# A change to a kernel

A Trainium2 kernel in Tile. Each change is traced through the code before it is run; then its result is given, and at the end why.

## The inputs

From the reference program:

~~~python
kernel_name = 'mk_adj_resnorm_d4_adj_128_9e183b'
~~~

The reference program's inputs, by name, type and shape:

~~~text
x: float32 [2708, 128]
adj: float32 [2708, 2708]
L0_gnn_W1: float32 [128, 128]
L0_gnn_b1: float32 [128]
L0_gnn_W2: float32 [128, 128]
L0_gnn_b2: float32 [128]
L1_gnn_W: float32 [128, 128]
L1_gnn_a: float32 [1, 256]
L2_gnn_W: float32 [128, 128]
L2_gnn_b: float32 [128]
L3_gnn_W: float32 [128, 256]
L3_gnn_b: float32 [128]
~~~

## The kernel

This version passes the check below. Parts that the changes do not touch are left out, as marked.

~~~python
from contextlib import ExitStack
import concourse.bass as bass
import concourse.tile as tile
from concourse import mybir
from concourse.masks import make_identity
from concourse._compat import with_exitstack
F32 = mybir.dt.float32
U32 = mybir.dt.uint32
I32 = mybir.dt.int32
BF16 = mybir.dt.bfloat16
AF = mybir.ActivationFunctionType
ALU = mybir.AluOpType
AX = mybir.AxisListType
P = 128
CW = 512
RES = 6
TOPK = 4
BJ = 62
KC = 126
# ... lines 20 to 25 left out
class Due:
    def __init__(self):
        self.n, self.work = 0, []
    def at(self, n, f, *args):
        self.work.append((n, len(self.work), f, args))
        self.work.sort(key=lambda w: w[:2])
# ... lines 32 to 56 left out
):
    nc = tc.nc
    N, D = x.shape
    assert D == P
    T = (N + P - 1) // P
# ... lines 62 to 64 left out
    C = len(starts)
    assert N - starts[-1] <= CW
    FULL = N // P
    LAST = N - FULL * P
    S = T - RES
    NB = (N + BJ - 1) // BJ
    NCH = NB // CH
    NQ = NB // 2
    assert NB == NCH * CH == NQ * 2 and NCH >= 8 and 2 * NCH <= 32 and NB * 2 <= P
    HALF = N // 2
    pw = [min(P, N - t * P) for t in range(T)]
# ... lines 76 to 82 left out
    chunk_tiles = [range(a // P, (a + w + P - 1) // P) for a, w in zip(starts, cw)]
    const = ctx.enter_context(tc.tile_pool(name="const", bufs=1))
    big = ctx.enter_context(tc.tile_pool(name="big", bufs=1))
    stream = ctx.enter_context(tc.tile_pool(name="stream", bufs=3))
    small = ctx.enter_context(tc.tile_pool(name="small", bufs=3))
    psum = ExitStack()
    acc_pool = psum.enter_context(tc.tile_pool(name="acc", bufs=6, space=bass.MemoryType.PSUM))
    mis_pool = psum.enter_context(tc.tile_pool(name="mis", bufs=2, space=bass.MemoryType.PSUM))
    dram = ctx.enter_context(tc.tile_pool(name="dram", bufs=1, space=bass.MemoryType.DRAM))
    def acc_tile():
        return acc_pool.tile([P, CW], F32, tag="acc", name="acc")
    def mis_tile():
        return mis_pool.tile([P, CW], F32, tag="mis", name="mis")
# ... lines 96 to 98 left out
    for _ in range(3):
        strip = stream.tile([P, N], F32, tag="strip", name="strip")
        nc.gpsimd.memset(strip, 0.0)
    xs = big.tile([P, T, D], F32, tag="xs", name="xs")
    if LAST:
        nc.gpsimd.memset(xs[:, FULL, :], 0.0)
    def load_x(ts):
        t0, t1 = ts[0], min(ts[-1] + 1, FULL)
        nc.sync.dma_start(xs[:, t0:t1, :], x[t0 * P : t1 * P, :].rearrange("(t p) d -> p t d", p=P))
        if t1 <= ts[-1]:
            nc.sync.dma_start(xs[:LAST, FULL, :], x[FULL * P :, :])
    ident = const.tile([P, P], F32, tag="ident", name="ident")
# ... lines 111 to 118 left out
        return load_const(bass.AP(tensor=src.tensor, offset=src.offset, ap=[[0, P], [1, cols]]), cols, name)
    hT = big.tile([P, N], F32, tag="hT", name="hT")
# ... lines 121 to 128 left out
        s = pool.tile([P, 4, CW], F32, tag="strip", name="part")
# ... lines 130 to 134 left out
    def spread(rows, engine=None):
        for g in range(1, GROUPS):
            (engine or nc.scalar.copy)(rows[few(g)], rows[few(0)])
    def by_panels(weights, done, tick=None, ready=(), first=None, behind=None):
        ready = list(ready)
        accs = {}
        def product(c, i, src, w):
            lhsT = weights(i)[few(c) if i == FULL else slice(None)]
            start = c not in accs
            if start:
                accs[c] = acc_tile()
            stop = tick is None and i == (FULL if c % GROUPS == 0 else FULL - 1)
            nc.tensor.matmul(accs[c][: lhsT.shape[-1], :w], lhsT=lhsT, rhs=src, start=start, stop=stop)
        for c in range(C):
            w = cw[c]
            for i in [*(first if first and c == 0 else range(FULL)), *([FULL] if c % GROUPS == 0 else [])]:
# ... lines 151 to 157 left out
                if i < S:
                    if i % 4 == 0:
                        if ready:
                            part = ready.pop(0)
                        elif behind is not None:
                            with tc.issue_after(behind):
                                part = load_panel(i // 4, c)
                            behind = None
                        else:
                            part = load_panel(i // 4, c)
# ... lines 168 to 196 left out
        t0, t1 = ts[0], ts[-1] + 1
# ... lines 198 to 200 left out
    def add_bias(b):
        nc.vector.tensor_add(xs, xs, b[:, None, :].to_broadcast([P, T, D]))
    def normalize(ts, xs):
        t0, t1 = ts[0], ts[-1] + 1
# ... lines 205 to 215 left out
    def linear(t, wgt):
        po = mis_tile()
        nc.tensor.matmul(po[: pw[t], :D], lhsT=hT[:, t * P : t * P + pw[t]], rhs=wgt, start=True, stop=True)
        return po
    deg = const.tile([P, T], F32, tag="deg", name="deg")
# ... lines 221 to 224 left out
    att1 = ctx.enter_context(tc.tile_pool(name="att1", bufs=1))
    rr = att1.tile([P, T], F32, tag="rr", name="rr")
    cc = att1.tile([P, T], F32, tag="cc", name="cc")
    e_r = att1.tile([P, T], F32, tag="e_r", name="e_r")
    f_r = att1.tile([P, T], F32, tag="f_r", name="f_r")
    f_out = att1.tile([P, T], F32, tag="f_out", name="f_out")
    csort = att1.tile([P, NQ], F32, tag="csort", name="csort")
    g_col = att1.tile([P, NQ], F32, tag="g_col", name="g_col")
    g_inv = att1.tile([P, NQ], F32, tag="g_inv", name="g_inv")
    cnt_max = att1.tile([P, 1], F32, tag="cnt_max", name="cnt_max")
    flag = att1.tile([P, 1], I32, tag="flag", name="flag")
    slot_e = att1.tile([P, NB], F32, tag="slot_e", name="slot_e")
    slot_f = att1.tile([P, NB], F32, tag="slot_f", name="slot_f")
    row_j = att1.tile([P, NQ], U32, tag="row_j", name="row_j")
    slot_i = [att1.tile([P, NB], U32, tag=f"slot_i{h}", name=f"slot_i{h}") for h in range(2)]
    def atile(shape, name, dt=F32):
        return att1.tile([P] + shape, dt, tag=name, name=name)
    iota_i = atile([P], "iota_i", I32)
    nc.gpsimd.iota(iota_i, pattern=[[1, P]], base=0, channel_multiplier=0)
    iota = atile([P], "iota")
    nc.vector.tensor_copy(iota, iota_i)
    node_i = atile([T], "node_i", I32)
    nc.gpsimd.iota(node_i, pattern=[[P, T]], base=0, channel_multiplier=1)
    node = atile([T], "node")
    nc.vector.tensor_copy(node, node_i)
    node_oob = atile([T], "node_oob")
    nc.vector.tensor_scalar_add(node_oob, node, -float(OOB))
    upper_b = atile([P], "upper_b", BF16)
    nc.gpsimd.memset(upper_b, 1.0)
    nc.gpsimd.affine_select(
        upper_b, upper_b, pattern=[[1, P]], compare_op=ALU.is_gt, fill=0.0, base=0, channel_multiplier=-1
    )
    not_before = atile([P], "not_before")
# ... lines 258 to 261 left out
    iota_b = atile([NB], "iota_b", BF16)
    nc.vector.tensor_copy(iota_b, iota[:, :NB])
    ones_b = atile([P], "ones_b", BF16)
    nc.vector.memset(ones_b, 1.0)
    ones_f = atile([P], "ones_f")
    nc.vector.memset(ones_f, 1.0)
    dead = atile([T], "dead")
    nc.vector.memset(dead, 0.0)
    if LAST:
        nc.vector.memset(dead[:, FULL : FULL + 1], 64.0)
        nc.vector.memset(dead[:LAST, FULL : FULL + 1], 0.0)
    after = atile([T], "after")
    for t in range(T):
# ... lines 275 to 280 stand in the diff
    sim = near_pool.tile([P, T, TOPK], F32, tag="sim", name="sim")
    y2_rows = dram.tile([N, D], F32, tag="y2_rows", name="y2_rows")
    xw_rows = dram.tile([N, D], F32, tag="xw_rows", name="xw_rows")
    with tc.tile_pool(name="knn", bufs=1) as knn:
        nsq = knn.tile([P, T], F32, tag="nsq", name="nsq")
        nsq3 = knn.tile([3, N], BF16, tag="nsq3", name="nsq3")
        ones3 = knn.tile([3, P], BF16, tag="ones3", name="ones3")
        nc.vector.memset(ones3, 1.0)
        zT = knn.tile([P, N], F32, tag="zT", name="zT")
        nc.vector.memset(nsq, 0.0)
        if LAST:
            nc.vector.memset(near[:, FULL, :], 0.0)
        zs = {}
        def make_z(ts):
            po = mis_tile()
            for k, t in enumerate(ts):
                nc.tensor.matmul(
                    po[: pw[t], k * D : (k + 1) * D], lhsT=hT[:, t * P : t * P + pw[t]], rhs=w1_sb, start=True, stop=True
                )
            for k, t in enumerate(ts):
                p = pw[t]
                z = zs[t] = knn.tile([P, D], F32, tag="z", name="z", bufs=8)
                nc.vector.scalar_tensor_tensor(
                    z[:p], po[:p, k * D : (k + 1) * D], dinv[:p, t : t + 1], b1_sb[:p], op0=ALU.mult, op1=ALU.add
                )
                nc.vector.scalar_tensor_tensor(z[:p], z[:p], 0.1, z[:p], op0=ALU.mult, op1=ALU.max)
                junk = small.tile([P, D], F32, tag="junk", name="junk")
                nc.vector.scalar_tensor_tensor(
                    junk[:p], z[:p], -1.0, z[:p], op0=ALU.mult, op1=ALU.mult, accum_out=nsq[:p, t : t + 1]
                )
        def turn_z(c, ts):
            pt = mis_tile()
            for k, t in enumerate(ts):
                nc.tensor.transpose(pt[:, k * P : k * P + pw[t]], zs[t][: pw[t]], ident[: pw[t], : pw[t]])
            nc.scalar.copy(zT[:, cols[c]], pt[:, : cw[c]])
        def split_norms(c, ts):
            t0, w = ts[0], len(ts)
            parts = small.tile([P, 4, 3], F32, tag="parts", name="parts")
            rest = small.tile([P, 4], F32, tag="rest", name="rest")
            part_b = small.tile([P, 4], BF16, tag="part_b", name="part_b")
# ... lines 321 to 327 left out
        def turn_norms(c, ts, parts):
            ps = mis_tile()
            for t in ts:
                o = t * P - starts[c]
                nc.tensor.transpose(ps[:3, o : o + pw[t]], parts[: pw[t], t - ts[0], :], ident[: pw[t], : pw[t]])
            nc.scalar.copy(nsq3[:, cols[c]], ps[:3, : cw[c]])
        accs = [acc_tile() for _ in range(C)]
        def add(c, i, src, first=False, last=False):
# ... lines 336 to 338 left out
        due = Due()
        def add_group(c, g, part, last=False):
# ... lines 341 to 361 left out
        with (
            tc.tile_pool(name="load", bufs=4) as load,
            tc.tile_pool(name="degp", bufs=2) as degp,
            tc.manual_schedule(engines={nc.tensor.engine}),
        ):
            wait = None
            for c in range(C):
# ... lines 369 to 392 left out
                dps = mis_tile()
# ... lines 394 to 400 left out
                if t0 + full < t1:
                    nc.vector.tensor_copy(deg[:LAST, t0 + full : t1], dps[:LAST, full : full + 1])
                inv_sqrt(dinv[:, t0:t1], deg[:, t0:t1])
                scale_rows(y, xs, dinv, ts)
                if c == C - 1:
                    spread(y[:, FULL, :])
                wait = (c, c, parts[c] if c < G else None, c == C - 1)
                if c == C - 2:
# ... lines 409 to 415 left out
                    b2_sb = load_rows(b2, D, "b2")
# ... lines 417 to 421 left out
            assert (C, G) == (6, 4)
# ... lines 423 to 428 left out
            for c in (2, 1, 0):
                for g in range(c + 1, C):
                    if (c, g) == (1, 4):
                        rest(4, 5, True)
                        finish(4)
                    rest(c, g, g == C - 1)
                finish(c)
            due.flush()
        wae = atile([D + 2], "wae")
        nc.vector.tensor_copy(wae[:, :D], wa_sb)
        for n, half in enumerate((1, 0)):
            junk = small.tile([P, D], F32, tag="junk", name="junk")
            nc.vector.scalar_tensor_tensor(
                junk, wa_sb, 1.0, a_sb[:, half * D : (half + 1) * D],
                op0=ALU.mult, op1=ALU.mult, accum_out=wae[:, D + n : D + n + 1],
            )
# ... lines 445 to 450 stand in the diff
            nc.vector.tensor_add(nr, nr, nsq[:, t0:t1, None].to_broadcast([P, t1 - t0, TOPK]))
            nc.vector.tensor_scalar(nr, nr, 0.0, DIST_EPS, op0=ALU.min, op1=ALU.subtract)
            nc.scalar.activation(sm, nr, AF.Ln, scale=-1.0)
            nc.scalar.activation(sm, sm, AF.Exp, scale=0.5)
            nc.scalar.activation(sm, sm, AF.Exp, scale=-0.5)
            dd = d2inv[:, t0:t1]
            nc.vector.tensor_reduce(dd, sm, AX.X, ALU.add)
            nc.vector.tensor_add(dd, dd, deg[:, t0:t1])
            nc.scalar.activation(dd, dd, AF.Ln)
            nc.scalar.activation(dd, dd, AF.Exp, scale=-0.5)
            if t1 < T:
                nc.gpsimd.tensor_mul(
                    y2[:, t0:t1, :], xs[:, t0:t1, :], d2inv[:, t0:t1, None].to_broadcast([P, t1 - t0, D])
                )
# ... lines 465 to 470 stand in the diff
                y2_rows[t0 * P : full * P, :].rearrange("(t p) d -> p t d", p=P), y2[:, t0:full, :]
            )
            if full < t1:
                ins = queue.dma_start(y2_rows[FULL * P :, :], y2[:LAST, FULL, :])
            return ins.ins
        ready = [load_panel(g, 0) for g in range(3)]
        tc.keep_in_program_order(nc.scalar.preload_act_table_set("natural_log_exp_and_others"))
        with tc.tile_pool(name="keys", bufs=3) as keys:
            for n, t in enumerate([*range(4, S), *range(4), *range(S, T)]):
                p = pw[t]
                z2 = small.tile([P, P], F32, tag="z", name="z2")
                nc.scalar.mul(z2[:, :p], zT[:, t * P : t * P + p], 2.0)
                key = keys.tile([P, N], F32, tag="key", name="key")
                pks = [acc_tile() for _ in range(C)]
# ... lines 485 to 487 left out
                if n:
                    for c in range(C):
                        norms(c)
                for c in range(C) if n else (5, 3, 2, 4, 1, 0):
                    if not n:
                        norms(c)
                    cs = cols[c]
                    nc.tensor.matmul(pks[c][:p, : cw[c]], lhsT=z2[:, :p], rhs=zT[:, cs], start=False, stop=True)
                    nc.scalar.copy(key[:p, cs], pks[c][:p, : cw[c]])
                nc.vector.max(near[:p, t, :], key[:p])
                nc.vector.max_index(where[:p, t, :], near[:p, t, :], key[:p])
                if t == T - 6:
                    weigh(range(0, T - 5))
# ... lines 501 to 506 stand in the diff
    js_pool = psum.enter_context(tc.tile_pool(name="places", bufs=1, space=bass.MemoryType.PSUM))
    rk_pool = psum.enter_context(tc.tile_pool(name="rk", bufs=1, space=bass.MemoryType.PSUM))
    wide = ctx.enter_context(tc.tile_pool(name="wide", bufs=1))
    xwe = wide.tile([P, T, D + 1], F32, tag="wide", name="xwe")
    late = ExitStack()
    got_pool = late.enter_context(tc.tile_pool(name="got", bufs=16, side="right"))
# ... lines 513 to 534 stand in the diff
            p = pw[t]
            o = t * P - starts[c]
            nc.tensor.matmul(
                acc[:, o : o + p], lhsT=near_sum[:p, t, :], rhs=ident[:p, :p], start=False, stop=(t == ts[-1])
            )
    if LAST:
        nc.gpsimd.memset(xwe[:, FULL, :], 0.0)
        nc.gpsimd.memset(cc[:, FULL:], 0.0)
    c_row = hT
    rows_m = atile([T], "rows_m")
    rows_d = atile([T], "rows_d")
    nc.vector.memset(rows_d, 0.0)
    add_bias(b2_sb)
    rk = rk_pool.tile([P, T], F32, tag="rk", name="rk")
    def norm0(ts):
        po = mis_tile()
        for k, t in enumerate(ts):
            nc.tensor.matmul(
                po[: pw[t], k * D : (k + 1) * D], lhsT=hT[:, t * P : t * P + pw[t]], rhs=w2_sb, start=True, stop=True
            )
        for k, t in enumerate(ts):
            p = pw[t]
            nc.vector.scalar_tensor_tensor(
                xs[:p, t, :], po[:p, k * D : (k + 1) * D], d2inv[:p, t : t + 1], xs[:p, t, :],
                op0=ALU.mult, op1=ALU.add,
            )
        normalize(ts, xs)
    xTs, masks = {}, {}
    def turn(c):
        pt = mis_tile()
        for t in chunk_tiles[c]:
            o = t * P - starts[c]
            nc.tensor.transpose(pt[:, o : o + pw[t]], xs[: pw[t], t, :], ident[: pw[t], : pw[t]])
        xTs[c] = sum_pool.tile([P, CW], F32, tag="xT", name="xT", bufs=3)
        nc.scalar.copy(xTs[c][:, : cw[c]], pt[:, : cw[c]])
    def find_c(c):
        pc = mis_tile()
        nc.tensor.matmul(pc[:, : cw[c]], lhsT=w_c, rhs=xTs[c][:, : cw[c]], start=True, stop=True)
        nc.scalar.copy(c_row[:, cols[c]], pc[:, : cw[c]])
        for t in chunk_tiles[c]:
            p, o = pw[t], t * P - starts[c]
            own = small.tile([P, P], F32, tag="junk", name="own")
            nc.vector.scalar_tensor_tensor(
                own[:p, :p], pc[:p, o : o + p], 1.0, ident[:p, :p], op0=ALU.mult, op1=ALU.mult,
                accum_out=cc[:p, t : t + 1],
            )
    def times_w(c, t):
        p, o = pw[t], t * P - starts[c]
        po = mis_tile()
        nc.tensor.matmul(po[:p, : D + 1], lhsT=xTs[c][:, o : o + p], rhs=wae[:, : D + 1], start=True, stop=True)
        nc.scalar.copy(xwe[:p, t, : D + 1], po[:p, : D + 1])
    def compare(t):
        p, o = pw[t], t * P
        s = cc[:p, t : t + 1]
        mask = masks[t] = sum_pool.tile([P, N], BF16, tag="mask", name="mask", bufs=3)
        if t in by_dve:
            nc.vector.tensor_scalar(
                mask[:p, : o + p], c_row[:p, : o + p], s, 0.0, op0=ALU.is_ge, op1=ALU.add,
                accum_out=rows_m[:p, t : t + 1],
            )
        else:
            nc.vector.tensor_scalar(mask[:p, : o + p], c_row[:p, : o + p], s, None, op0=ALU.is_ge)
        eq = small.tile([P, P], F32, tag="junk", name="eq")
        nc.vector.scalar_tensor_tensor(
# ... lines 599 to 605 stand in the diff
            junk = sum_pool.tile([P, N], BF16, tag="copy", name="junk")
            nc.scalar.activation(junk[:p, :w], masks[t][:p, :w], AF.Copy, accum_out=rows_m[:p, t : t + 1])
    def rank_columns(t):
        p = pw[t]
        for u in range(t):
            nc.tensor.matmul(
                rk[:, u : u + 1], lhsT=masks[t][:p, u * P : (u + 1) * P], rhs=ones_b[:p, :1],
                start=(t == 1 and u == 0), stop=(t == T - 1), skip_group_check=True,
# ... lines 614 to 666 stand in the diff
        )
        due.flush()
    late.close()
    sums = ExitStack()
    more_pool = sums.enter_context(tc.tile_pool(name="more", bufs=2, side="right"))
    ready = [load_panel(g, 0, more_pool if (g + 1) % 5 > 2 else stream) for g in range(S // 4)]
    ready.append(load_panel(0, 1))
    lwx = ctx.enter_context(tc.tile_pool(name="lwx", bufs=1))
    val_q = lwx.tile([P, T, 3, NQ], F32, tag="xws", name="val_q")
    val_b = lwx.tile([P, T, 3, NB], F32, tag="lw", name="val_b")
    lc_pool = sums.enter_context(tc.tile_pool(name="lc", bufs=1))
    lc = lc_pool.tile([P, T, 32], F32, tag="lc", name="lc")
    with tc.tile_pool(name="rank", bufs=1) as rank:
        def rtile(shape, name, dt=F32):
            return rank.tile([P] + shape, dt, tag=name, name=name)
        order = ExitStack()
        order.enter_context(tc.manual_schedule(engines={nc.tensor.engine, nc.vector.engine, nc.scalar.engine}))
        nc.vector.tensor_copy(rr, xwe[:, :, D])
        nc.scalar.activation(e_r, rr, AF.Exp)
        nc.scalar.activation(f_r, rr, AF.Exp, scale=0.01)
        def on_all(row, col, n0=0, n1=NQ):
            for o in range(n0 * P, min(n1 * P, row.shape[-1]), CW):
                e = min(row.shape[-1], o + CW)
                ps = mis_tile()
                for k in range(o, e, P):
                    nc.tensor.transpose(ps[:, k - o : k - o + P], col[:, k // P : k // P + 1].to_broadcast([P, P]), ident)
                nc.scalar.activation(row[:, o:e], ps[:, : e - o], AF.Exp, scale=0.99)
        nc.gpsimd.dma_start(
            xw_rows[: FULL * P, :].rearrange("(t p) d -> p t d", p=P), xwe[:, :FULL, :D]
        )
        nc.gpsimd.dma_start(xw_rows[FULL * P :, :], xwe[:LAST, FULL, :D])
        nc.vector.memset(lc[:, :, 2 * NCH :], 0.0)
        neg_r = rtile([T], "neg_r")
        nc.vector.tensor_scalar_mul(neg_r, rr, -1.0)
        rk_f = rtile([T], "rk_f")
        nc.vector.memset(rk_f, float(OOB))
# ... lines 703 to 705 left out
        lp = pw[T - 1]
# ... lines 707 to 709 left out
            first = big.tile([P, n, T], F32, tag="hT", name=name)
# ... lines 711 to 775 left out
        hot_in = big.tile([P, N], F32, tag="hT", name="hot_in")
        in_q = val_q[:, :, 2, :]
        grid_q = [P, T, NQ]
        nc.vector.tensor_tensor(
            in_q, tile_j[:, :, None].to_broadcast(grid_q), iota[:, None, :NQ].to_broadcast(grid_q), op=ALU.is_equal
        )
        for n, v in enumerate((node_oob, cc)):
            nc.vector.tensor_mul(val_q[:, :, n, :], in_q, v[:, :, None].to_broadcast(grid_q))
        def ranked(js):
            nc.vector.tensor_scalar_add(row_j, js[:, :NQ], float(OOB))
            nc.vector.tensor_copy(csort, js[:, NQ : 2 * NQ])
            xws = lwx.tile([P, NQ, D], F32, tag="xws", name="xws")
            nc.gpsimd.memset(xws, 0.0)
            nc.scalar.activation(g_col, csort, AF.Exp, scale=0.99)
            nc.scalar.activation(g_inv, csort, AF.Exp, scale=-0.99)
            return xws
        blk = rtile([T], "blk")
        blk_b = rtile([T], "blk_b", BF16)
        in_b = rtile([T, NB], "in_b", BF16)
        half_t = (T + 1) // 2
        halves = [(0, half_t), (half_t, T)]
        def find_blocks():
            c_edge = to_all(c_part)
            for t0, t1 in halves:
                n = t1 - t0
                ge = rtile([half_t, NB - 1], "ge")
                nc.vector.tensor_tensor(
                    ge[:, :n, :], c_edge[:, None, 1:NB].to_broadcast([P, n, NB - 1]),
                    neg_r[:, t0:t1, None].to_broadcast([P, n, NB - 1]), op=ALU.is_ge,
                )
                nc.vector.tensor_reduce(blk[:, t0:t1], ge[:, :n, :], AX.X, ALU.add)
                nc.vector.tensor_add(blk_b[:, t0:t1], blk[:, t0:t1], dead[:, t0:t1])
            for t0, t1 in halves:
                n = t1 - t0
                nc.vector.tensor_tensor(
                    in_b[:, t0:t1, :], blk_b[:, t0:t1, None].to_broadcast([P, n, NB]),
                    iota_b[:, None, :].to_broadcast([P, n, NB]), op=ALU.is_equal,
                )
            nc.vector.scalar_tensor_tensor(f_out, deg, 0.0, f_r, op0=ALU.is_gt, op1=ALU.mult)
            nc.vector.tensor_scalar_mul(f_out, f_out, -1.0)
        neg_e = rtile([T], "neg_e")
        def find_values():
            nc.vector.tensor_scalar_mul(neg_e, e_r, -1.0)
            for n, v in enumerate((node_oob, neg_e, f_r)):
# ... lines 820 to 826 stand in the diff
                    ps = mis_tile()
                    nc.tensor.matmul(ps[:, : (t1 - t0) * NB], lhsT=lhs, rhs=rhs, start=True, stop=True)
                    nc.scalar.copy(dst[:, t0:t1, :].rearrange("p t b -> p (t b)"), ps[:, : (t1 - t0) * NB])
        pos = rtile([T], "pos")
        def find_places():
# ... lines 832 to 837 stand in the diff
            nc.vector.tensor_reduce(pos, place, AX.X, ALU.add)
        def listed(sl):
            lw = lwx.tile([P, NB, BJ + 2], F32, tag="lw", name="lw")
            in_turn = sl[:, : 3 * NB].rearrange("p (v chain m) -> p v m chain", v=3, m=CH)
            for h in range(2):
                nc.vector.tensor_scalar(
                    slot_i[h].rearrange("p (m chain) -> p m chain", m=CH), in_turn[:, 0], 2.0, 2.0 * OOB + h,
                    op0=ALU.mult, op1=ALU.add,
                )
            for n, (v, at) in enumerate(((slot_e, KC), (slot_f, KC + 1))):
                nc.vector.tensor_scalar_add(
                    v.rearrange("p (m chain) -> p m chain", m=CH), in_turn[:, n + 1], ident[:, at : at + 1]
# ... lines 850 to 852 left out
        def weights(lw, g_row, blocks):
            for s in blocks:
                for b in (s, s + 1):
                    w, g = lw[:, b, 2:], g_row[:, b * (BJ + 2) + 2 : (b + 1) * (BJ + 2)]
                    if b % 2:
                        nc.vector.tensor_scalar(
                            w, g, slot_e[:, b : b + 1], slot_f[:, b : b + 1], op0=ALU.mult, op1=ALU.add
                        )
                    else:
                        nc.scalar.activation(w, g, AF.Relu, scale=slot_e[:, b : b + 1], bias=slot_f[:, b : b + 1])
# ... lines 863 to 865 left out
        carry = big.tile([P, NQ * P], F32, tag="y", name="carry")
        fold = rtile([2 * NCH], "fold")
        sel = rtile([2 * NB], "sel")
        plain = lwx.tile([P, 2], F32, tag="plain", name="plain")
        def find_sel():
            nc.vector.tensor_add(plain, ident[:, 0:2], ident[:, BJ + 2 : BJ + 4])
            nc.vector.tensor_add(plain[:, 1:2], plain[:, 0:1], plain[:, 1:2])
            nc.vector.tensor_scalar(plain[:, 0:1], plain[:, 1:2], -1.0, 1.0, op0=ALU.mult, op1=ALU.add)
            nc.vector.tensor_add(fold, ident[:, : 2 * NCH], ident[:, 32 : 32 + 2 * NCH])
            for g in (64, 96):
                nc.vector.tensor_add(fold, fold, ident[:, g : g + 2 * NCH])
# ... lines 877 to 889 left out
        def end_sums(c):
# ... lines 891 to 893 left out
            ps = mis_tile()
# ... lines 895 to 899 left out
        def between(c, i0):
# ... lines 901 to 914 left out
            if (c, i0) == (1, 8):
                work["hot"] = [ones_at(pos, n) for n in range(3)]
                work["xws"] = ranked(work["js"])
                work["sl"] = js_pool.tile([P, CW], F32, tag="places", name="sl")
            if (c, i0) == (1, 20):
                into_places(work["sl"], work["hot"][0], val_b, 0)
                work["hot"].append(ones_at(pos, 3))
                work["g_row"] = wide.tile([P, NQ * P], F32, tag="wide", name="g_row")
                on_all(work["g_row"], csort, 0, 4)
            if c == 2 and i0 < 16:
                if i0 < 12:
                    into_places(work["sl"], work["hot"][i0 // 4 + 1], val_b, i0 // 4 + 1)
                n0 = (4, 12, 20, NQ)[i0 // 4]
                on_all(work["g_row"], csort, n0, n0 + 8)
            if (c, i0) == (2, 8):
                work["lw"] = listed(work["sl"])
            if (c, i0) == (3, 4):
                work["gb"] = big.tile([P, N], F32, tag="hT", name="gb")
                on_all(work["gb"], rr, 0, 12)
            if (c, i0) == (3, 8):
                on_all(work["gb"], rr, 12, T)
            if (c, i0) in ((2, 20), (3, 20), (4, 20)):
                weights(work["lw"], work["g_row"], range((c - 2) * 16, min((c - 1) * 16, NB), 2))
        for c in range(C):
            w = cw[c]
            for i0 in range(0, FULL, 4):
                if i0 < S:
                    n = c * G + i0 // 4
                    part = ready[n] if n < len(ready) else load_next(n)
                for i in range(i0, min(i0 + 4, FULL)):
                    src = part[:, i % 4, :w] if i < S else res[:, i - S, cols[c]]
                    part_sum(c, i, i % 4, src, last=i + 4 >= FULL and (i % 4 or c % GROUPS) > 0)
                if i0 == 0 and c:
                    end_sums(c - 1)
                if i0 + 4 >= FULL and c % GROUPS == 0:
                    for n in range(c, c + GROUPS):
                        part_sum(n, FULL, 0, res[few(n), FULL - S, cols[n]], few(n), last=n == c)
                between(c, i0)
        xws, lw, gb = work["xws"], work["lw"], work["gb"]
        end_sums(C - 1)
        order.close()
    def gather_xw(q):
        nc.gpsimd.indirect_dma_start(
# ... lines 958 to 966 stand in the diff
        err = pool.tile([P, w], F32, tag=f"err{w}", name="err")
        nc.vector.tensor_mul(err, inv, num[:, :w])
        return err
    def mix_2(inv, err):
        nc.vector.scalar_tensor_tensor(inv, err, 2.0, inv, op0=ALU.subtract, op1=ALU.mult)
    def mix_3(w, q, inv, col):
        nc.vector.scalar_tensor_tensor(
            inv, gb[:, col : col + w], g_inv[:, q : q + 1], inv, op0=ALU.max, op1=ALU.mult
        )
    def add_up(w, q, inv, haccs):
        for o in range(0, w, CW):
            e = min(w, o + CW)
            nc.tensor.matmul(
                haccs[:, o:e], lhsT=xws[:, q, :], rhs=inv[:, o:e], start=(q == 0), stop=(q == NQ - 1)
            )
    sums.close()
    psum.close()
    adj_half = adjT.rearrange("n (h k) -> (n h) k", h=2)
    WIDE = 2 * CW
    NARROW = HALF - WIDE
    assert 0 < NARROW <= CW
    def block(s):
        return s % NCH * CH + s // NCH
    steps = [(h, q) for h in range(2) for q in range(NQ)]
    rows = {}
    def load(i):
        h, q = steps[i]
        rows[i] = stream.tile([P, 2, HALF], F32, tag="strip", name="rows")
        for n in range(2):
            nc.gpsimd.indirect_dma_start(
                out=rows[i][:KC, n, :], out_offset=None, in_=adj_half[:, :],
                in_offset=bass.IndirectOffsetOnAxis(ap=slot_i[h][:KC, 2 * q + n : 2 * q + n + 1], axis=0),
                bounds_check=2 * N - 1, oob_is_err=False,
            )
            b = block(2 * q + n)
            nc.sync.dma_start(
                rows[i][KC : KC + 2, n, :], carry[2 * b : 2 * b + 2, h * HALF : (h + 1) * HALF]
            )
        if h == 0:
            gather_xw(q)
    m_rows = wide.tile([P, T, D], F32, tag="wide", name="m_rows")
    mT = m_rows.rearrange("p t d -> p (t d)")[:, :N]
    mixed = carry.rearrange("p (t d) -> p t d", d=D)
# ... lines 1010 to 1024 stand in the diff
                    num = dps.tile([P, 3 * CW], F32, tag="num", name="num")
                    for i in range(T):
                        wts = dense.tile([P, P], F32, tag="wts", name="wts", bufs=2)
                        nc.vector.tensor_scalar(
# ... lines 1029 to 1046 stand in the diff
                nc.scalar.copy(mT[:, h * HALF : (h + 1) * HALF], hacc[:, :HALF])
    def block_layer():
        with (
            tc.tile_pool(name="own", bufs=2) as own,
            tc.tile_pool(name="ops", bufs=1, space=bass.MemoryType.PSUM) as ops,
        ):
            nc.scalar.preload_act_table_set("natural_log_exp_and_others")
            nums, invs, haccs = {}, {}, {}
            pieces = {"wide": (0, WIDE, 2), "narrow": (WIDE, NARROW, 1)}
            def find_num(i, piece):
                q, (c0, w, bufs) = steps[i][1], pieces[piece]
                num = nums[i, piece] = ops.tile([P, w], F32, tag=f"num{w}", name="num", bufs=bufs)
                for o in range(0, w, CW):
                    e = min(w, o + CW)
                    for n in range(2):
                        nc.tensor.matmul(
                            num[n * (BJ + 2) : (n + 1) * (BJ + 2), o:e], lhsT=lw[:, 2 * q + n, :],
                            rhs=rows[i][:, n, c0 + o : c0 + e], start=True, stop=True,
                        )
            def find_inv(i, piece):
                invs[i, piece] = invert(pieces[piece][1], nums[i, piece], own, 3)
            def keep(i, piece, err):
                (h, q), (c0, w, _) = steps[i], pieces[piece]
                for n in range(2):
                    b = block(2 * q + n) + 1
                    if b % CH:
                        o = h * HALF + c0
                        nc.sync.dma_start(
                            carry[2 * b : 2 * b + 2, o : o + w], err[n * (BJ + 2) : n * (BJ + 2) + 2, :]
                        )
            def add(i):
                h, q = steps[i]
                if q == 0:
                    haccs[h] = ops.tile([P, 3 * CW], F32, tag="hacc", name="hacc")
                for piece, (c0, w, _) in pieces.items():
                    add_up(w, q, invs[i, piece], haccs[h][:, c0 : c0 + w])
            engines = {nc.tensor, nc.vector, nc.scalar, nc.sync, nc.gpsimd}
            with tc.manual_schedule(engines={e.engine for e in engines}):
# ... lines 1085 to 1127 left out
    def two_layers(arm, first):
        nonlocal acc_pool, mis_pool, hT
        acc_pool = arm.enter_context(tc.tile_pool(name="acc2", bufs=3, space=bass.MemoryType.PSUM))
        mis_pool = arm.enter_context(tc.tile_pool(name="mis2", bufs=5, space=bass.MemoryType.PSUM))
        hT = gb
# ... lines 1133 to 1154 left out
        def end_layer2(c, ts):
            for t in ts:
                p = pw[t]
                po = linear(t, wl_sb)
# ... lines 1159 to 1165 left out
        for t in range(T):
# ... lines 1167 to 1169 left out
            xT = small.tile([P, P], F32, tag="z", name="xT")
            nc.scalar.copy(xT[:, :p], pt[:, :p])
            po = mis_tile()
# ... lines 1173 to 1175 left out
        def end_layer3(c, ts):
            for t in ts:
                p = pw[t]
                po = linear(t, wh_sb)
# ... lines 1180 to 1198 left out
def kernel(**inputs):
# ... lines 1200 to 1218 left out
    for name, a in ins:
        a = np.ascontiguousarray(a)
        arrays[f"in_{name}"] = a
        args.append(nc.dram_tensor(f"in_{name}", a.shape, mybir.dt.from_np(a.dtype), kind="ExternalInput").ap())
    shape = arrays["in_x"].shape
    args.append(nc.dram_tensor("out_0", shape, F32, kind="ExternalOutput").ap())
# ... lines 1225 to 1228 left out
~~~

## The check

Each version is built for the chip and then run in the instruction-level simulator with its race detector on. The run must end, and the outputs must be finite and agree with the reference within bounds. A version can fail by a data race, a semaphore race, a deadlock, NaN or inf, wrong values, a read of memory that it has not written, or a refusal by the build. The simulator fills memory that was never written with NaN and refuses most reads of bytes that still belong to an earlier tile. Tile gives a tile its slot at its first write; tiles of one tag take their slots in the order in which the code first writes them, while other ready work may be reordered; a deadlock over slots is found when the kernel is built.

## Change 1, to the kernel above

~~~diff
--- before.py
+++ after.py
@@ -275,6 +275,9 @@
         nc.gpsimd.memset(after[:, t : t + 1], float(N - t * P - pw[t]))
     edge = atile([NB], "edge")
     nc.vector.tensor_scalar_mul(edge, iota[:, :NB], float(BJ))
+    own_sim = atile([T], "own_sim")
+    lone = atile([T], "lone")
+    nc.vector.memset(lone, 0.0)
     near_pool = ctx.enter_context(tc.tile_pool(name="near", bufs=1))
     near = near_pool.tile([P, T, 8], F32, tag="near", name="near")
     where = near_pool.tile([P, T, 8], U32, tag="where", name="where")
@@ -445,6 +448,32 @@
         w_c = atile([P], "w_c")
         nc.vector.tensor_copy(w_c, wae[:, D + 1 :].to_broadcast([P, P]))
         y2 = big.tile([P, T, D], F32, tag="y", name="y2")
+        def others(ts, engine):
+            t0, t1 = ts[0], ts[-1] + 1
+            n = t1 - t0
+            wf, eq, sm = near[:, t0:t1, :TOPK], near[:, t0:t1, TOPK:], sim[:, t0:t1, :]
+            own = own_sim[:, t0:t1]
+            four = slot_e[:, : 4 * n].rearrange("p (t k) -> p t k", k=4)
+            three = slot_e[:, : 3 * n].rearrange("p (t k) -> p t k", k=3)
+            nc.scalar.copy(wf, where[:, t0:t1, :TOPK])
+            nc.vector.tensor_tensor(
+                eq, wf, node[:, t0:t1, None].to_broadcast([P, n, TOPK]), op=ALU.is_equal
+            )
+            engine.tensor_mul(four, eq, sm)
+            engine.tensor_add(own, four[:, :, 0], four[:, :, 1])
+            for k in (2, 3):
+                engine.tensor_add(own, own, four[:, :, k])
+            for k in (1, 2, 3):
+                engine.tensor_add(eq[:, :, k], eq[:, :, k - 1], eq[:, :, k])
+            for v in (wf, sm):
+                engine.tensor_sub(three, v[:, :, 1:], v[:, :, :3])
+                engine.tensor_mul(three, three, eq[:, :, :3])
+                engine.tensor_add(v[:, :, :3], v[:, :, :3], three)
+            engine.tensor_copy(where[:, t0:t1, TOPK : TOPK + 3], wf[:, :, :3])
+            for t in ts:
+                engine.tensor_scalar(
+                    lone[: pw[t], t : t + 1], eq[: pw[t], t - t0, 3:], -1.0, 1.0, op0=ALU.mult, op1=ALU.add
+                )
         def weigh(ts):
             t0, t1 = ts[0], ts[-1] + 1
             nr, sm = near[:, t0:t1, :TOPK], sim[:, t0:t1, :]
@@ -465,6 +494,9 @@
             else:
                 scale_rows(y2, xs, d2inv, ts)
                 spread(y2[:, FULL, :])
+            if t1 < T:
+                for a in range(t0, t1, 11):
+                    others(range(a, min(a + 11, t1)), nc.gpsimd)
             full = min(t1, FULL)
             queue = nc.gpsimd if t1 < T else nc.sync
             ins = queue.dma_start(
@@ -501,6 +533,7 @@
                 if t == T - 3:
                     weigh(range(T - 5, T - 2))
             written = weigh(range(T - 2, T))
+            others(range(T - 2, T), nc.vector)
     psum.close()
     acc_pool = psum.enter_context(tc.tile_pool(name="acc1", bufs=3, space=bass.MemoryType.PSUM))
     mis_pool = psum.enter_context(tc.tile_pool(name="mis1", bufs=3, space=bass.MemoryType.PSUM))
@@ -513,22 +546,21 @@
     near_sum_pool = late.enter_context(tc.tile_pool(name="near_sum", bufs=1, side="right"))
     sum_pool = late.enter_context(tc.tile_pool(name="sum", bufs=1, side="right"))
     near_sum = near_sum_pool.tile([P, T, D], F32, tag="near_sum", name="near_sum")
+    def gather_near(got, t, k):
+        p = pw[t]
+        nc.gpsimd.indirect_dma_start(
+            out=got[:p, :], out_offset=None, in_=y2_rows[:, :],
+            in_offset=bass.IndirectOffsetOnAxis(ap=where[:p, t, k : k + 1], axis=0),
+            bounds_check=N - 1, oob_is_err=False,
+        )
     def sum_near(t):
         p = pw[t]
         g = near_sum[:p, t, :]
-        for k in range(TOPK):
+        nc.vector.tensor_scalar_mul(g, y2[:p, t, :], own_sim[:p, t : t + 1])
+        for k in range(TOPK - 1):
             got = got_pool.tile([P, D], F32, tag="got", name="got")
-            nc.gpsimd.indirect_dma_start(
-                out=got[:p, :], out_offset=None, in_=y2_rows[:, :],
-                in_offset=bass.IndirectOffsetOnAxis(ap=where[:p, t, k : k + 1], axis=0),
-                bounds_check=N - 1, oob_is_err=False,
-            )
-            if k == 0:
-                nc.vector.tensor_scalar_mul(g, got[:p], sim[:p, t, k : k + 1])
-            else:
-                nc.vector.scalar_tensor_tensor(
-                    g, got[:p], sim[:p, t, k : k + 1], g, op0=ALU.mult, op1=ALU.add
-                )
+            gather_near(got, t, TOPK + k)
+            nc.vector.scalar_tensor_tensor(g, got[:p], sim[:p, t, k : k + 1], g, op0=ALU.mult, op1=ALU.add)
     def add_near(c, acc):
         ts = chunk_tiles[c]
         for t in ts:
@@ -599,7 +631,7 @@
             eq[:p, :p], c_row[:p, o : o + p], s, not_before[:p, :p], op0=ALU.is_equal, op1=ALU.mult,
             accum_out=rows_d[:p, t : t + 1],
         )
-    by_dve = (chunk_tiles[C - 2][-1], T - 1)
+    by_dve = (T - 1,)
     def rank_rows(t):
         p, w = pw[t], t * P + pw[t]
         if t not in by_dve:
@@ -614,53 +646,37 @@
             )
     due = Due()
     at = due.at
-    near_at = [28, 32, 37, 41] + [42 + (24 * (t - 4)) // 5 for t in range(4, 15)] + [97, 102, 109, 116, 123, 128, 131]
+    near_at = [24 + (23 * t) // 5 for t in range(T)]
     for t in range(T):
         at(near_at[t], sum_near, t)
+    ended = [-16]
     def end_pass2(c, acc):
-        n = max(due.n + 1, near_at[chunk_tiles[c][-1]] + 3)
+        n = max(due.n + 1, near_at[chunk_tiles[c][-1]] + 3, ended[-1] + 16)
+        ended.append(n)
         ts = chunk_tiles[c]
         def finish():
             add_near(c, acc)
             nc.scalar.copy(hT[:, cols[c]], acc[:, : cw[c]])
         at(n, finish)
-        if c < C - 2:
+        if c < C - 1:
             at(n + 2, norm0, ts)
             at(n + 9, turn, c)
             at(n + 11, find_c, c)
             for k, t in enumerate(ts):
                 at(n + 13 + 2 * k, compare, t)
-                if c < C - 3:
-                    at(n + 14 + 2 * k, times_w, c, t)
+                at(n + 14 + 2 * k, times_w, c, t)
                 at(n + 16 + 2 * k, rank_rows, t)
                 if t:
-                    at(n + 19 + 2 * k, rank_columns, t)
-        elif c == C - 2:
+                    at(n + 17 + 2 * k, rank_columns, t)
+        else:
             at(n + 2, norm0, ts)
-            at(n + 9, turn, c)
-            at(n + 11, find_c, c)
-            at(n + 13, compare, ts[0])
-        else:
-            a, b, d = chunk_tiles[C - 2]
-            at(n + 1, rank_rows, a)
-            at(n + 2, compare, b)
-            at(n + 3, rank_rows, b)
-            at(n + 4, norm0, ts)
-            for t in chunk_tiles[C - 3]:
-                at(n + 5, times_w, C - 3, t)
-            at(n + 6, compare, d)
-            at(n + 7, rank_columns, a)
-            at(n + 7, rank_columns, b)
-            at(n + 8, turn, c)
-            at(n + 9, find_c, c)
-            at(n + 10, rank_columns, d)
-            for t in chunk_tiles[C - 2]:
-                at(n + 10, times_w, C - 2, t)
+            at(n + 3, turn, c)
+            at(n + 4, find_c, c)
             for k, t in enumerate(ts):
-                at(n + 11 + k, compare, t)
-                at(n + 11 + k, times_w, c, t)
-                at(n + 11 + k, rank_rows, t)
-                at(n + 14 + k, rank_columns, t)
+                at(n + 5 + k, compare, t)
+                at(n + 5 + k, times_w, c, t)
+                at(n + 5 + k, rank_rows, t)
+                at(n + 6 + k, rank_columns, t)
     with tc.manual_schedule(engines={nc.tensor.engine, nc.vector.engine, nc.scalar.engine}):
         by_panels(
             rows_of(y2), end_pass2, due.tick, ready, [*range(S - 4), *range(S, T - 2), *range(S - 4, S), T - 2], written
@@ -820,7 +836,13 @@
                 nc.vector.tensor_mul(val_b[:, :, n, :], in_b, v[:, :, None].to_broadcast([P, T, NB]))
         counts = wide.tile([P, 2, T, NB], F32, tag="wide", name="counts")
         totals, place = counts[:, 0], counts[:, 1]
+        lone_part = rtile([1], "lone_part")
+        lone_all = rtile([1], "lone_all")
         def count():
+            nc.vector.tensor_reduce(lone_part, lone, AX.X, ALU.add)
+            ps = mis_tile()
+            nc.tensor.matmul(ps[:, :1], lhsT=ones_f, rhs=lone_part, start=True, stop=True)
+            nc.scalar.copy(lone_all, ps[:, :1])
             for t0, t1 in halves:
                 rhs = in_b[:, t0:t1, :].rearrange("p t b -> p (t b)")
                 for dst, lhs in ((totals, ones_b), (place, upper_b)):
@@ -832,6 +854,7 @@
             for t in range(1, T):
                 nc.vector.tensor_add(totals[:, t, :], totals[:, t - 1, :], totals[:, t, :])
             nc.vector.reduce_max(cnt_max, totals[:, T - 1, :], AX.X)
+            nc.vector.scalar_tensor_tensor(cnt_max, lone_all, float(P), cnt_max, op0=ALU.mult, op1=ALU.add)
             nc.vector.tensor_copy(flag, cnt_max)
             nc.vector.tensor_add(place[:, 1:, :], place[:, 1:, :], totals[:, : T - 1, :])
             nc.vector.tensor_mul(place, place, in_b)
@@ -958,9 +981,12 @@
             out=xws[:, q, :], out_offset=None, in_=xw_rows[:, :],
             in_offset=bass.IndirectOffsetOnAxis(ap=row_j[:, q : q + 1], axis=0), bounds_check=N - 1, oob_is_err=False,
         )
-    def invert(w, num, pool, bufs):
+    def invert(w, num, pool, bufs, sums=True):
         inv = pool.tile([P, w], F32, tag=f"inv{w}", name="inv", bufs=bufs)
-        nc.scalar.activation(inv, num[:, :w], AF.Ln, scale=plain[:, 0:1], bias=plain[:, 1:2])
+        if sums:
+            nc.scalar.activation(inv, num[:, :w], AF.Ln, scale=plain[:, 0:1], bias=plain[:, 1:2])
+        else:
+            nc.scalar.activation(inv, num[:, :w], AF.Ln)
         nc.scalar.activation(inv, inv, AF.Exp, scale=-1.0)
         return inv
     def mix_1(w, num, inv, pool):
@@ -1010,15 +1036,71 @@
     EARLY = HALF // P
     over = nc.values_load(flag[0:1, 0:1], min_val=0, max_val=N)
     def dense_layer():
+        nonlocal mis_pool, hT
         with (
             tc.tile_pool(name="dense", bufs=1) as dense,
             tc.tile_pool(name="dps", bufs=1, space=bass.MemoryType.PSUM) as dps,
+            tc.tile_pool(name="dmis", bufs=2, space=bass.MemoryType.PSUM) as mis_pool,
         ):
             nc.scalar.preload_act_table_set("natural_log_exp_and_others")
-            for q in range(NQ):
-                ps = dps.tile([P, 3 * CW], F32, tag="num", name="ps")
-                nc.tensor.transpose(ps[:, :P], csort[:, q : q + 1].to_broadcast([P, P]), ident)
-                nc.scalar.activation(carry[:, q * P : (q + 1) * P], ps[:, :P], AF.Exp, scale=0.99)
+            hT = gb
+            y2g = carry.rearrange("p (t d) -> p t d", d=D)
+            nc.sync.dma_start(y2g[:, :FULL, :], y2_rows[: FULL * P, :].rearrange("(t p) d -> p t d", p=P))
+            nc.sync.dma_start(y2g[:LAST, FULL, :], y2_rows[FULL * P :, :])
+            load_x(range(T))
+            add_bias(b2_sb)
+            def strip_of(i, h):
+                s = stream.tile([P, HALF], F32, tag="strip", name="part")
+                nc.sync.dma_start(s[: pw[i]], adjT[i * P : i * P + pw[i], h * HALF : (h + 1) * HALF])
+                return s
+            def product(out, weights, i, s):
+                for c0 in range(0, HALF, CW):
+                    c1 = min(HALF, c0 + CW)
+                    nc.tensor.matmul(
+                        out[:, c0:c1], lhsT=weights, rhs=s[: pw[i], c0:c1], start=(i == 0), stop=(i == T - 1)
+                    )
+            for h in range(2):
+                hacc = dps.tile([P, 3 * CW], F32, tag="hacc", name="hacc")
+                for i in range(T):
+                    product(hacc, y2g[: pw[i], i, :], i, strip_of(i, h))
+                nc.scalar.copy(hT[:, h * HALF : (h + 1) * HALF], hacc[:, :HALF])
+            nc.vector.memset(xws[:, FULL, :], 0.0)
+            nc.vector.memset(rr, 0.0)
+            nc.vector.memset(csort, 0.0)
+            for t in range(T):
+                p, o = pw[t], t * P
+                g = dense.tile([P, D], F32, tag="g", name="g")
+                nc.vector.tensor_scalar_mul(g[:p], y2g[:p, t, :], own_sim[:p, t : t + 1])
+                fourth = small.tile([P, 1], F32, tag="fourth", name="fourth")
+                nc.vector.tensor_mul(fourth[:p], lone[:p, t : t + 1], sim[:p, t, TOPK - 1 :])
+                for k, w in [*((TOPK + k, sim[:p, t, k : k + 1]) for k in range(TOPK - 1)), (TOPK - 1, fourth[:p])]:
+                    got = dense.tile([P, D], F32, tag="got", name="got")
+                    gather_near(got, t, k)
+                    nc.vector.scalar_tensor_tensor(g[:p], got[:p], w, g[:p], op0=ALU.mult, op1=ALU.add)
+                ps = mis_tile()
+                nc.tensor.transpose(ps[:, :p], g[:p], ident[:p, :p])
+                nc.vector.tensor_add(hT[:, o : o + p], hT[:, o : o + p], ps[:, :p])
+            for c in range(C):
+                norm0(chunk_tiles[c])
+            for t in range(T):
+                p = pw[t]
+                ps = mis_tile()
+                nc.tensor.transpose(ps[:, :p], xs[:p, t, :], ident[:p, :p])
+                xT = dense.tile([P, P], F32, tag="xT", name="xT")
+                nc.scalar.copy(xT[:, :p], ps[:, :p])
+                po = mis_tile()
+                nc.tensor.matmul(po[:p, : D + 2], lhsT=xT[:, :p], rhs=wae, start=True, stop=True)
+                nc.scalar.copy(xws[:p, t, :], po[:p, :D])
+                nc.vector.tensor_copy(rr[:p, t : t + 1], po[:p, D : D + 1])
+                nc.vector.tensor_copy(csort[:p, t : t + 1], po[:p, D + 1 : D + 2])
+            nc.scalar.activation(e_r, rr, AF.Exp)
+            nc.scalar.activation(f_r, rr, AF.Exp, scale=0.01)
+            nc.scalar.activation(g_col, csort, AF.Exp, scale=0.99)
+            nc.scalar.activation(g_inv, csort, AF.Exp, scale=-0.99)
+            nc.vector.scalar_tensor_tensor(f_out, deg, 0.0, f_r, op0=ALU.is_gt, op1=ALU.mult)
+            nc.vector.tensor_scalar_mul(f_out, f_out, -1.0)
+            on_all(gb, rr)
+            on_all(carry, csort)
             for h in range(2):
                 hacc = dps.tile([P, 3 * CW], F32, tag="hacc", name="hacc")
                 for q in range(NQ):
@@ -1029,18 +1111,10 @@
                             wts[: pw[i]], carry[: pw[i], q * P : (q + 1) * P],
                             e_r[: pw[i], i : i + 1], f_r[: pw[i], i : i + 1], op0=ALU.mult, op1=ALU.max,
                         )
-                        s = stream.tile([P, HALF], F32, tag="strip", name="part")
-                        nc.sync.dma_start(s[: pw[i]], adjT[i * P : i * P + pw[i], h * HALF : (h + 1) * HALF])
-                        for c0 in range(0, HALF, CW):
-                            c1 = min(HALF, c0 + CW)
-                            nc.tensor.matmul(
-                                num[:, c0:c1], lhsT=wts[: pw[i]], rhs=s[: pw[i], c0:c1],
-                                start=(i == 0), stop=(i == T - 1),
-                            )
+                        product(num, wts[: pw[i]], i, strip_of(i, h))
                     if h == 0:
-                        gather_xw(q)
                         nc.scalar.mul(xws[:, q, :], xws[:, q, :], g_col[:, q : q + 1])
-                    inv = invert(HALF, num, dense, 1)
+                    inv = invert(HALF, num, dense, 1, sums=False)
                     mix_2(inv, mix_1(HALF, num, inv, dense))
                     mix_3(HALF, q, inv, h * HALF)
                     add_up(HALF, q, inv, hacc)
~~~

### Trace

1. The hunks in order.
- New tiles `own_sim`, `lone` ([P, T], pool `att1`); `lone` is zeroed.
- New `others`: reads `where`, `node`, `sim`; writes `near`, `sim`, `where[:, :, 4:7]`, `own_sim`, `lone`; uses `slot_e` as scratch.
- `weigh` calls `others` on GpSimd in runs of at most 11 tiles; the last two tiles go to VectorE after `written`.
- `sum_near`: one product from `y2` and `own_sim`, three gathers instead of four.
- `by_dve`, `near_at`, `end_pass2`: new due times inside `manual_schedule`; tags `xT` and `mask` (bufs=3), `mis1`, `acc1`, `rk`.
- `count` and `find_places`: `lone_part`, `lone_all`, one more `mis` tile, `cnt_max`, `flag`.
- `invert` gains `sums`.
- `dense_layer` is rewritten, with a PSUM pool `dmis`; it calls `norm0`, `on_all`, `load_x`.

2. Sizes. The old `near_at` has 4 + 11 + 7 = 22 entries, so T = 22, S = 16, and C = 6. `csort` is [P, NQ] and the dense branch writes `csort[:p, t]` up to t = 21, which needs NQ >= 22. `2 * NCH <= 32` and `NB * 2 <= P` bound NB at 64; N lies in (2688, 2816), so NB = ceil(N/62) is 44 to 46. `weights` covers `min(48, NB)`. NB is even and equals NCH·CH: 44 gives NQ = 22 = T. The old code names three tiles `a, b, d` in chunk 4, and the last chunk then holds the rest.

3. Does the scratch fit `slot_e` [P, NB]? `weigh(range(0, 17))` gives runs 0..10 (n = 11, 44 columns) and 11..16 (n = 6). `4 * 11 = 44 <= NB`. Later calls have n = 3 and n = 2. `four` and `three` are written before they are read. The later writer `listed` writes the same tile, so Tile tracks that pair.

4. Does `others` read unwritten bytes in tile 21, which has only LAST live rows? `nc.scalar.copy(wf, where[:, t0:t1, :TOPK])` reads all 128 partitions for t = 20, 21. The visible writer is `nc.vector.max_index(where[:p, t, :], ...)`, with p = pw[21] = LAST < 128. The visible clearing of tile FULL in this scope is `nc.vector.memset(near[:, FULL, :], 0.0)`, which covers `near`, not `where`. The diff adds no memset of `where`.

5. Could an unprinted line clear `where`? Lines 275 to 294 are fully shown between listing and diff: allocation, then `sim`, the DRAM tiles, and the `knn` pool. The key loop and `weigh` are shown apart from lines 485 to 487, which sit between `pks` and the calls of `norms(c)`. The old readers used only `where[:p, t, k : k + 1]`, so nothing needed the dead rows. Lines 321 to 428 are partly left out; no printed line writes `where[LAST:, 21, :]`.

6. LAST is nonzero: `nc.gpsimd.dma_start(xw_rows[FULL * P :, :], xwe[:LAST, FULL, :D])` runs without a guard and `y2[:, FULL, :]` indexes T = 22 tiles, so FULL = 21. The call `others(range(T - 2, T), nc.vector)` is unconditional. So ScalarE reads rows LAST..127 of `where[:, 21, 0:4]`, which no instruction wrote under that name.

7. What does the simulator make of that read? `near_pool` opens before `knn`, on `ctx`, after `const`, `big`, `stream`, `small`, `att1`, all still open, so no printed earlier tile held those bytes. They hold the NaN fill. Read as U32, that pattern is a large finite integer (0x7FC00000 or all ones), and the copy turns it into a finite float in `wf`. The statement lists a read of unwritten memory as a failure, yet describes refusal only for bytes of an earlier tile. Both cases are followed.

8. The case where the read is let through, dead rows of tile 21. `eq` = (large == node) = 0. `sm` there: `near` was 0, `nsq` 0, so `nr` = −DIST_EPS and `sim` is finite. `four` = 0, `own` = 0, `three` = (difference)·0 = 0. `tensor_copy(where[..., 4:7], wf[..., :3])` converts the large float back to U32, finite. `lone` is written only on `[: pw[t]]`, and `sum_near` reads `[:p]`. Nothing reaches an output. The restriction on `lone` shows the dead rows are handled as junk downstream, but it does not cover the read itself.

9. The arithmetic on a live row. With self at k = 1: eq = 0,1,0,0; own = sim1; cumulative eq = 0,1,1,1; v becomes v0, v2, v3; column 3 stays. Sum = own·y2[self] + three others, equal to the old sum. `lone` = 1 − eq[3] = 0. Indices below 2816 are exact in fp32. `d2inv` is reduced from `sm` before `others` rewrites it, in program order. Overwriting `near` is harmless once `sm` is formed; `node` holds t·128 + partition.

10. Operands. GpSimd touches only SBUF. On VectorE both inputs start at partition 0. `eq[:, :, k]` slices keep the partition in dim 0. The new matmul has fp32 on both sides, `ones_f` and `lone_part`, one column in a fresh `mis` tile with start and stop.

11. The `rk` group. `start=(t == 1 and u == 0)` clears the bank's bits once, per the Trainium skill, "PSUM — Partial Sum Buffer", so t = 1 must come first. For c = 0, n >= near_at[3] + 3 = 40; t = 1 is due at n + 19. Chunk 1 has n' >= n + 16, first `rank_columns` at n' + 17. Order holds. Chunk 4 (three tiles) ends at n4 + 21; chunk 5 starts at n5 + 6 >= n4 + 22. t = 21 is last.

12. Slots. `mask` bufs=3: compare(k=3) at n + 19 needs the slot of k = 0, freed at n + 17. Next chunk's compare at >= n + 29. Chunk 5 (three tiles, for three slots): compare at n5 + 5 >= n4 + 21. `xT` readers end at n + 20. `c_row = hT`: `find_c(c)` at n + 11 follows `norm0` at n + 2 on the same columns. `by_dve` now holds only tile 21, and every other tile gets `rank_rows`. No cycle appears.

13. `flag`. `lone_all` is written in `count`; the order of `count` and `find_places` is in lines left out. With every node among its own four nearest, `lone_all` = 0 and `flag` keeps its value inside `max_val=N`.

14. Dense branch. PSUM: `hacc` 3 + `num` 3 + `dmis` 2 = 8 banks, the full count, after `psum.close()`. It rebinds `mis_pool` and `hT`; `two_layers` rebinds both again. Which arm runs, and the SBUF total, depend on lines left out. The new `dense` tiles add about 1.5 KiB per partition.

15. Weighing. The one printed defect is the all-partition read of `where[:, 21, :4]`, executed on every schedule, with no writer for rows LAST..127, and it comes before every other changed section in execution. If the checker tracks written bytes it stops there; otherwise step 8 shows the junk is contained and the run passes. Build trouble in the dense branch is possible but not shown. The forecast is a read of unwritten memory.

Verdict before the run: it reads memory that it has not written, or goes out of bounds (chance of passing: 38 in 100).

### Result

The version read memory that it had not written, or went out of bounds.

~~~text
RuntimeError: Attempt to read data for sbuf tensor where_178 (id: 51) accessed memory that's partially uninitialized
~~~

## Trying a fix

Steps 4 to 7 found this fault: where_178 (id 51) is the tile `where`, partly uninitialized because rows LAST..127 of tile FULL have no writer before `nc.scalar.copy(wf, where[:, t0:t1, :TOPK])`. The repair gives them zeros beside the clearing of `near`.

~~~diff
--- before.py
+++ after.py
@@ -294,4 +294,5 @@
         if LAST:
             nc.vector.memset(near[:, FULL, :], 0.0)
+            nc.vector.tensor_copy(where[:, FULL, :], near[:, FULL, :])
         zs = {}
         def make_z(ts):
~~~

The copy writes all eight columns of tile FULL on every partition, and `max_index` later replaces only the live rows. The dead rows then hold index 0, which differs from their `node` values, so they add nothing. No tile or slot is added. The risk is a second fault behind the first, in the new due times, the rewritten `flag` or the dense branch; the build already went through, so a pass is likely. Chance of passing: 80 in 100.

The patched version passed the check.

The run confirms that clearing rows LAST..127 of `where[:, FULL, :]` ends the refused read; the patched version was not run on a chip. The patch gives those rows a writer, at the price of one small VectorE copy that follows the clear of `near`, and gives up no part of the change. By the code no output depends on those rows, so it only quiets the check and leaves the outputs as they were. Another place to mend, not tried, is the copy in `others`, cut to `pw[t]` rows for tile FULL. That none of the left-out lines writes those rows first was a guess, which the failing run bears out.

## Why change 1 failed

The deciding rule comes from the message: a read like this ScalarE copy's is refused when any byte of it was never written, whatever becomes of the value. Before the change, `where[:p, t, k : k + 1]` protected these lines by stopping at the live rows.

By the code only the checker objects (not run on a chip): the operations work per partition, `lone` is written on `[: pw[t]]`, and the gathers and sums read `[:p]`.

The trace in hindsight. Step 4 decided it, and steps 5 and 6 confirmed it. One clause of step 15 is false: the read does not come before every other changed section, since the memset of `lone` and the `others` calls inside `weigh` are changed code that comes before `others(range(T - 2, T), nc.vector)`. The forecast does not rest on that clause. The result settles the doubt of steps 7 and 15: the simulator refuses never-written bytes at this read, so the branch followed in step 8 never occurs. It also settles step 5, which rested on left-out lines: none of them clears those rows. Step 7's fill patterns were a guess. Step 2's NB = 44 holds without CH: NB is even, NCH lies between 8 and 16, and 46 has no divisor in that range. Steps 13 and 14 rested on left-out lines. The patched version keeps the schedule and the dense branch, so the build trouble feared in step 15 does not arise.

To carry over. When a change adds an instruction that reads the short last row tile past its live rows, alone or together with other tiles, check each source for a writer on the dead rows. A clear of a neighbouring tensor such as `near` does not cover `where`.
